# A change to a kernel

A Trainium2 kernel in raw Bass. Each change is traced through the code before it is run; then its result is given, and at the end why.

## The inputs

The reference program's inputs, by name, type and shape:

~~~text
L0_attn_x: float32 [8, 512, 128]
L0_attn_norm_w: float32 [128]
L0_attn_in_proj_w: float32 [772, 128]
L0_attn_conv_w: float32 [256, 1, 4]
L0_attn_conv_b: float32 [256]
L0_attn_A_log: float32 [4]
L0_attn_D: float32 [4]
L0_attn_dt_bias: float32 [4]
L0_attn_out_proj_w: float32 [128, 256]
L0_ffn_Wg: float32 [8, 128]
L0_ffn_W1: float32 [8, 512, 128]
L0_ffn_b1: float32 [8, 512]
L0_ffn_Wo: float32 [128, 256]
L0_ffn_bo: float32 [128]
L1_attn_ln_w: float32 [128]
L1_attn_ln_b: float32 [128]
L1_attn_Wh: float32 [128, 512]
L1_attn_bh: float32 [512]
L1_attn_Wqk: float32 [128, 128]
L1_attn_bqk: float32 [128]
L1_attn_qk_w: float32 [4, 128]
L1_attn_qk_b: float32 [4, 128]
L1_attn_rel_table: float32 [32]
L1_attn_Wout: float32 [256, 128]
L1_attn_bout: float32 [128]
L1_ffn_w_gate: int32 [384, 128]
L1_ffn_w_up: int32 [384, 128]
L1_ffn_w_down: int32 [128, 384]
~~~

## The kernel

This version passes the check below. Parts that the changes do not touch are left out, as marked.

~~~python
import concourse.bass as bass
from concourse import mybir
from contextlib import ExitStack
ALU = mybir.AluOpType
ACT = mybir.ActivationFunctionType
AX = mybir.AxisListType
F32 = mybir.dt.float32
F32R = mybir.dt.float32r
BF16 = mybir.dt.bfloat16
I32 = mybir.dt.int32
U32 = mybir.dt.uint32
P = 128
SEQS, TOK = 8, 512
CH = TOK // P
NT = SEQS * CH
HEADS, HD = 4, 64
INNER = HEADS * HD
EXPERTS, HID = 8, 256
# ... lines 19 to 24 left out
GCAP = tuple(n * TOK for n in GSEQS)
GTILES = tuple(2 * n // P + EXPERTS - 1 for n in GCAP)
GFIRST = (0, GTILES[0])
SLOTS = sum(GTILES)
# ... lines 29 to 37 left out
def build(nc, x_in, vectors, rows, in_wT, W1T, b1, squares, W4, b4, Wff, out):
    ctx = ExitStack()
    with ctx:
# ... lines 41 to 50 left out
        def bank(b):
            return ps[:, b, :]
        ident = sb("ident", [P, P])
# ... lines 54 to 98 left out
        z_cols, near, before = w_in[:, 0:TOK], w_in[:, TOK:TOK + P], w_in[:, TOK + P:TOK + 2 * P]
# ... lines 100 to 138 left out
        g_rows = [nc.dram_tensor(f"g_rows{g}", [GTILES[g] * P, HID], F32, kind="Internal").ap() for g in range(2)]
# ... lines 140 to 144 left out
        NC = NT * HEADS
        dt_t, ecum_t, etail_t, dec_t = (sb(n, [P, SEQS, CH, HEADS]) for n in ("dt_t", "ecum_t", "etail_t", "dec_t"))
        expA = sb("expA", [P, HEADS])
        parts = sb("parts", [P, NT, P], BF16)
# ... lines 149 to 241 left out
        slotT_made, slot_hi, slot_lo, h_made, tanh_made, g_made = (
# ... lines 243 to 271 left out
        QUADS = [(g, q) for g in range(2) for q in range((GTILES[g] + 3) // 4)]
        def quad_tiles(g, q):
            return range(4 * q, min(4 * q + 4, GTILES[g]))
        def quad_loads(n):
            return 16 * sum(len(quad_tiles(*QUADS[m])) for m in range(n % AHEAD, n + 1, AHEAD))
        def quad_end(n):
            g, q = QUADS[n]
            return GFIRST[g] + quad_tiles(g, q)[-1] + 1
        PAIRS = (max(GTILES) + 1) // 2
        def ring(g, j):
            return 2 * PAIRS * g + j
        def group(i):
            return 0 if i < SPLIT else 1
        def gseqs(g):
            return slice(g * SPLIT, SPLIT + g * (SEQS - SPLIT))
        def gate_at(step):
            return [(i, step - CH * (i + 1)) for i in range(SEQS)]
        def partsT_bank(b):
            return (bank(6)[0:HALF, 0:3 * P // 2], bank(7)[0:HALF, INNER:INNER + 3 * P // 2])[b].bitcast(BF16)
        def cum_own(b):
            return (bank(4)[:, 0:HALF], bank(7)[:, INNER:INNER + HALF])[b]
        def cum_all(b):
            return (bank(4)[:, HALF:2 * HALF], bank(7)[:, INNER + HALF:INNER + 2 * HALF])[b]
        def resB_done(engine, i):
            if i < 3:
                engine.wait_ge(resB_tile, (i + 1) * CH)
            else:
                engine.wait_ge(resB_made, i - 2)
        def z_ring(stage, i):
# ... lines 301 to 309 stand in the diff
        FIRST_Z = (2, 5)
        MOE_BANKS = (2, 7)
# ... lines 312 to 318 stand in the diff
                sp.dma_start(X[:].rearrange("p (j two) c d -> p j (two c) d", two=2)[:, j],
                             x_pairs[j].rearrange("(c p) d -> p c d", p=P)).then_inc(x_loaded, 16)
            def w1_pair(j):
                sp.dma_start(w1.rearrange("p (j two) n -> p j two n", two=2)[:, j],
                             w1_pairs[j].rearrange("e p n -> p e n")).then_inc(w1_loaded, 16)
            x_pairs = x_in.rearrange("(j two) t d -> j (two t) d", two=2)
            w1_pairs = W1T.rearrange("(j two) p n -> j two p n", two=2)
            def next_x(j):
                sp.wait_ge(x_loaded, 16 * j)
                x_pair(j)
            def next_w1(j):
                sp.wait_ge(w1_loaded, 16 * j)
                w1_pair(j)
            x_pair(0)
            for dst, src in ((columns[:], vectors), (w_in[:], in_wT), (shared[:], rows.to_broadcast([P, 296])),
                             (b1r, b1.rearrange("o (e n) -> (o e) n", e=EXPERTS))):
                sp.dma_start(dst, src).then_inc(early_loaded, 16)
            w1_pair(0)
            next_x(1)
            next_w1(1)
            next_x(2)
# ... lines 340 to 353 left out
            def decay_rows(b):
# ... lines 355 to 359 left out
                sp.dma_start(parts[0:3 * HEADS, b * NT // 2:(b + 1) * NT // 2, :],
# ... lines 361 to 372 left out
            def load_quad(n):
                g, q = QUADS[n]
# ... lines 375 to 384 left out
            def store_pair(g, j, many):
                r = ring(g, j)
                sp.wait_ge(g_made, GFIRST[g] + j + many)
# ... lines 388 to 392 left out
            for n, (g, q) in enumerate(QUADS):
                for j in quad_tiles(g, q):
                    if j % 2 == 1 or j == GTILES[g] - 1:
                        store_pair(g, j - j % 2, 1 + j % 2)
                    if j == min(4 * q + 2, GTILES[g] - 1) and n + AHEAD < len(QUADS):
                        if QUADS[n + AHEAD] == (1, 0):
# ... lines 399 to 409 left out
        def _(pool):
            pool.memset(ident[:], 0.0).then_inc(set_g, 1)
# ... lines 412 to 417 left out
            pool.affine_select(out=ident[:], in_=ident[:], compare_op=ALU.not_equal, fill=1.0, base=0,
# ... lines 419 to 426 left out
            pool.tensor_copy(identb[:], ident[:]).then_inc(consts, 1)
# ... lines 428 to 433 left out
            def power(stage, i):
                n = stage * SEQS + i
                k = 2 if stage == 2 else 1
                pool.wait_ge(zvar_made, n - SEQS + 1)
                pool.wait_ge(z_made, n * CH)
                pool.tensor_tensor(rstds[:, 0:k], vars_t[:, 0:k], mhalf[:, 0:k], ALU.pow).then_inc(zpow_made, 1)
            def res_power(stage, i):
                pool.wait_ge(rvar_made, RES_AT[stage, i] + 1)
                pool.tensor_tensor(rtemp[:, 0] if stage == 2 else res_rstd[:, i], rvar[:], mhalf[:, 0], ALU.pow)\
                    .then_inc(rpow_made, 1)
            def scatter(i, c):
                if c == 0 and i in (0, SPLIT):
                    pool.wait_ge(cleared[group(i)], 16 * (GROWS[group(i)] // CLEAR))
                pool.wait_ge(dest_made, i + 1)
                pool.wait_ge(z_made, (SEQS + i) * CH + c + 1)
                for k in range(2):
                    pool.indirect_dma_start(z_rows[group(i)], bass.IndirectOffsetOnAxis(ap=dest[:, i, k, c:c + 1], axis=0),
                                            Zr[i % 4][:, c], None).then_inc(scattered[i % 4], 16)
            def gather(t):
                i, c = divmod(t, CH)
                if t in (0, SPLIT * CH):
                    pool.wait_ge(back_made, group(i) + 1)
                    for k in range(4):
                        pool.wait_ge(slot_stored[k], 16 * (PAIRS // 4) * (group(i) + 1))
                if t >= CH:
                    pool.wait_ge(acc_made, t - CH + 1)
                for k in range(2):
                    pool.indirect_dma_start(got[:, c, k], None, g_rows[group(i)],
                                            bass.IndirectOffsetOnAxis(ap=back[:, i, k, c:c + 1], axis=0))\
                        .then_inc(gathered[c], 16)
            def gate(step, place):
                for i, at in gate_at(step):
                    if place == 0 and at == 2:
                        res_power(1, i)
                    if place == 0 and at == 4:
                        power(1, i)
                if place == 1:
                    for i, c in SCATTER_AT.get(step, ()):
                        scatter(i, c)
# ... lines 473 to 523 left out
            def late_dt(part):
# ... lines 525 to 534 left out
                if part == 3:
# ... lines 536 to 540 left out
                    step(pool.tensor_tensor(m[:, 7].rearrange("p (t h) -> p t h", h=HEADS),
                                            dt.rearrange("p (t h) -> p t h", h=HEADS),
                                            expA[:].unsqueeze(1).to_broadcast([P, NT // 2, HEADS]), ALU.mult))
# ... lines 544 to 561 left out
            def stepA(i, c, par, first=False, last=False):
                gate(i * CH + c, 0)
# ... lines 564 to 576 left out
                gate(i * CH + c, 1)
                if first:
                    late_dt(c)
            def gateA(t, c, par):
                pool.wait_ge(yf_made, 2 * t + 2)
                pool.wait_ge(gz_made, 2 * (t // CH) + 2)
                pool.tensor_tensor(yf[:, c % 2], yf[:, c % 2], gz[par][:, :, cols(c)], ALU.mult).then_inc(yg_made, 1)
            def stageA(i, par, first=False, last=False):
                for c in range(CH):
                    stepA(i, c, par, first, last)
            for k in range(1, 4):
                convA(0, k)
            stageA(0, 0, first=True)
            pool.wait_ge(rel_loaded, 16 * (P // GROUP))
            pool.affine_select(out=near, in_=near, compare_op=ALU.is_ge, fill=FAR, base=0,
                               pattern=[[1, P]], channel_multiplier=-1).then_inc(fillers, 1)
            stageA(1, 1)
            for n, (lo, w, hi) in enumerate(((w4_lo, w4s, w4_hi), (wff_lo, wff, wff_hi))):
                pool.wait_ge(set_a, n + 3)
                pool.tensor_tensor(lo[:], w[:], hi[:].bitcast(F32), ALU.subtract).then_inc(wlo_made, 1)
# ... lines 597 to 615 stand in the diff
                j = i + 2
                if i + 4 < SEQS:
                    gather((i + 4) * CH)
                    gather((i + 4) * CH + 1)
                power(2 + j // SEQS, j % SEQS)
                if i + 4 < SEQS:
                    gather((i + 4) * CH + 2)
                    gather((i + 4) * CH + 3)
                if i + 3 < SEQS:
                    res_power(2, i + 3)
                if i > 0:
                    res_power(3, i - 1)
                pool.wait_ge(cz_made, (i + 1) * CH)
                pool.tensor_tensor(z1[:], z1[:], bout_rows[:].unsqueeze(1).to_broadcast([P, CH, P]), ALU.add)\
                    .then_inc(czb_made, 1)
            for i in range(SEQS):
                stageC(i)
            power(3, 2)
            res_power(3, SEQS - 1)
            def lastD(i):
                pool.wait_ge(ladd_made, (i + 1) * CH)
                pool.tensor_tensor(X[:, i], X[:, i], last_add, ALU.add).then_inc(x_final, 1)
            def stageD(i, first=0, last=False):
                if not last and first < 2:
                    power(3, i + 2)
                if first < 1:
                    lastD(i - 2)
                if first < 2:
                    res_power(4, i - 1)
            for i in range(SEQS):
                stageD(i, first=max(2 - i, 0), last=i >= SEQS - 2)
            res_power(4, SEQS - 1)
            lastD(SEQS - 2)
        @block.scalar
        def _(act):
# ... lines 651 to 655 left out
            def z(stage, i, tiles=range(CH)):
                n = stage * SEQS + i
                if tiles[0] == 0:
# ... lines 659 to 664 left out
                    elif stage == 2 and i < 2:
# ... lines 666 to 681 left out
            def gate(step, place):
                for i, at in gate_at(step):
                    if place == 0 and at in (5, 6):
                        z(1, i, range(2 * at - 10, 2 * at - 8))
                    if place == 0 and at == 7:
                        act.wait_ge(z_cols_T, i + 1)
                        act.wait_ge(logits_made, i)
                        act.activation(z_cols, bank(7), ACT.Copy).then_inc(z_cols_made, 1)
# ... lines 690 to 695 left out
            for k in range(2):
                act.activation(one_hot[k], ident[0:EXPERTS, 4 * k:4 * k + 4].unsqueeze(2).to_broadcast([EXPERTS, 4, P]), ACT.Copy)\
# ... lines 698 to 748 left out
            def bcA(i, n, par):
# ... lines 750 to 753 left out
                elif not isinstance(i, int) or i > 0:
# ... lines 755 to 770 left out
            def stepA(i, c, par, first=False, last=False):
                if c < CH - 1:
                    decayA(i, c + 1)
                gate(i * CH + c, 0)
# ... lines 775 to 823 left out
                    act.wait_ge(h_made, quad_end(n - 2))
                act.activation(ZT_hi[n % 2][:], bank(4), ACT.Copy).then_inc(slot_hi, 1)
            def slot_tanh(n):
                act.wait_ge(h_made, n + 1)
                if n >= 4:
                    act.wait_ge(g_made, n - 3)
                act.activation(half_tanh[:, n % 4], bank(H_BANKS[n % 4])[:, HID:2 * HID], ACT.Tanh, scale=0.5).then_inc(tanh_made, 1)
            def accT_copy(t, b):
                act.wait_ge(accT_in_psum, t + 1)
                if t > 1:
                    act.wait_ge(moe_made, t - 1)
                act.activation(accT[:, t % 2], bank(b)[:, 0:HID].rearrange("p (k n) -> p k n", k=2), ACT.Copy)\
                    .then_inc(accT_made, 1)
            def weights_exp(g):
                act.wait_ge(below_made, 2 * (g + 1))
                act.activation(below[:, gseqs(g)], below[:, gseqs(g)], ACT.Exp).then_inc(gate_a, 1)
            slot_halves(0)
            for n, (g, q) in enumerate(QUADS):
                for j in quad_tiles(g, q):
                    if j == 4:
                        weights_exp(g)
# ... lines 845 to 855 stand in the diff
            def siluC(i, par, n):
                act.wait_ge(cproj_made, i * 5 + PROJ_AT[n] + 1)
                if n == 0:
                    act.wait_ge(var_made, i * 4)
                    act.activation(qkf[:], bank(2), ACT.Silu).then_inc(cact_made, 1)
                elif n in (1, 4):
                    k = 1 if n == 1 else 0
                    if not isinstance(i, int) or i > 0:
                        act.wait_ge(o_made, (i - 1) * 2)
                    act.activation(vt[par][:, 2 * k:2 * k + 2, :], bank(3 + k).rearrange("p (c n) -> p c n", c=2),
                                   ACT.Silu).then_inc(cact_made, 1)
                else:
                    if not isinstance(i, int) or i > 0:
                        act.wait_ge(og_made, (i - 1) * 2)
                    act.activation(gt[par][:, n - 2], bank(n - 2), ACT.Silu).then_inc(cact_made, 1)
            def kvC(i, c):
                act.wait_ge(kv_made, i * 3 + c + 1)
                act.wait_ge(o_made, i * 2)
                act.activation(kvs[:, c], bank(3)[:, 0:HID], ACT.Copy, scale=1.0 / GROUP).then_inc(kvs_made, 1)
            def siluD(i, m):
# ... lines 876 to 952 left out
        def _(dve):
# ... lines 954 to 957 left out
            def stats(stage, i):
                bn_stats(stage, i)
                bn_aggr(stage, i)
# ... lines 961 to 976 left out
            def bn_stats(stage, i):
                n = stage * SEQS + i
                dve.wait_ge(mv_made, n * CH)
                if stage > 0:
                    dve.wait_ge(x_new, n - SEQS + 1)
                for c in range(CH):
                    dve.bn_stats(stats_t[:, c], X[:, i, c]).then_inc(stats_made, 1)
            def bn_aggr(stage, i):
                n = stage * SEQS + i
                dve.wait_ge(stats_made, (n + 1) * CH)
                dve.wait_ge(scale_made, n)
                for c in range(CH):
                    dve.bn_aggr(mv[:, c], stats_t[:, c]).then_inc(mv_made, 1)
                if stage > 0:
                    dve.wait_ge(mv_made, (n + 1) * CH)
                    dve.wait_ge(zpow_made, n - SEQS)
                    ins = dve.tensor_scalar(vars_t[:, 0], mv[:, :, 1], LN_EPS, None, ALU.add)
                    if stage == 2:
                        ins = dve.tensor_scalar(vars_t[:, 1], mv[:, :, 1], 1.0 + LN_EPS, LN_EPS * LN_EPS, ALU.mult, ALU.add)
                    ins.then_inc(zvar_made, 1)
            def x_add(stage, i):
                n = RES_AT[stage, i]
                dve.wait_ge(rpow_made, n + 1)
                if stage == 2:
                    ln_op(dve.tensor_tensor(res_rstd[:, i], rtemp[:, 0], weight[:, i], ALU.mult))
                    dve.wait_ge(ln_step, steps_ln[0])
                for c in range(CH):
                    ins = dve.scalar_tensor_tensor(X[:, i, c], RES[:, i, c], res_rstd[:, i, c:c + 1], X[:, i, c],
                                                   ALU.mult, ALU.add)
                ins.then_inc(x_new, 1)
                constant(stage, i)
# ... lines 1008 to 1020 left out
            def rstats(stage, i):
                rbn_stats(stage, i)
                rbn_aggr(stage, i)
            def rbn_stats(stage, i):
                n = RES_AT[stage, i]
                dve.wait_ge(rmv_made, n * CH)
                if stage == 1:
                    dve.wait_ge(resA_made, (i + 1) * CH)
                elif stage == 2:
                    resB_done(dve, i)
                elif stage == 3:
                    dve.wait_ge(resC_made, i + 1)
                else:
                    dve.wait_ge(resD_made, i + 1)
                for c in range(CH):
                    dve.bn_stats(rstats_t[:, c], RES[:, i, c]).then_inc(rstats_made, 1)
            def rbn_aggr(stage, i):
                n = RES_AT[stage, i]
                dve.wait_ge(rstats_made, (n + 1) * CH)
                dve.wait_ge(rpow_made, n)
                for c in range(CH):
                    dve.bn_aggr(rmv[:, c], rstats_t[:, c]).then_inc(rmv_made, 1)
                dve.wait_ge(rmv_made, (n + 1) * CH)
                ln_op(dve.tensor_copy(means[:, stage - 1, i], rmv[:, :, 0]))
                if stage == 2:
                    ln_op(dve.tensor_tensor(wsquare[:, i], weight[:, i], weight[:, i], ALU.mult))
                    dve.wait_ge(ln_step, steps_ln[0])
                    ln_op(dve.tensor_tensor(wsquare[:, i], wsquare[:, i], rmv[:, :, 1], ALU.mult))
                    dve.wait_ge(ln_step, steps_ln[0])
                    dve.tensor_scalar(rvar[:], wsquare[:, i], LN_EPS, None, ALU.add).then_inc(rvar_made, 1)
                else:
                    dve.tensor_scalar(rvar[:], rmv[:, :, 1], LN_EPS, None, ALU.add).then_inc(rvar_made, 1)
# ... lines 1053 to 1056 left out
            def gate_logits(i, step):
                dve.wait_ge(YT_made, min(step, NT))
                dve.wait_ge(out_made, min(step - 1, NT))
# ... lines 1060 to 1103 left out
            def gate_rows(i, step):
                dve.wait_ge(YT_made, min(step, NT))
                dve.wait_ge(out_made, min(step - 1, NT))
# ... lines 1107 to 1119 left out
            def slot_table(g, part):
                T, done = GTILES[g], g * 15
# ... lines 1122 to 1147 left out
                elif part == 1:
# ... lines 1149 to 1169 left out
            def gate(step, place):
                for i, at in gate_at(step):
                    if place == 1 and at == 4:
                        scales(1, i)
                    if place == 1 and at == 8:
                        gate_logits(i, step)
                    if place == 2 and at == 8:
                        gate_picks(i)
                    if place == 2 and at == 9:
                        gate_rows(i, step)
                        gate_dests(i)
                    if place == 2 and at in (10, 11, 12) and i + 1 in (SPLIT, SEQS):
                        slot_table(group(i), at - 10)
                    if place == 2 and at == 1:
                        rstats(1, i)
                    if place == 2 and at == 2:
                        x_add(1, i)
                    if place == 2 and at == 3:
                        stats(1, i)
            dve.memset(credit[:, 1:2], 0.0).then_inc(hf_made, DCREDIT)
            def vars0(i):
                bn_aggr(0, i)
# ... lines 1192 to 1206 left out
            cb = lambda a: a.unsqueeze(1).to_broadcast([P, NT // 2, HEADS])
# ... lines 1208 to 1218 left out
            def dt_steps(part):
# ... lines 1220 to 1227 left out
                elif part == 1:
# ... lines 1229 to 1265 left out
            def stage0(i):
                if i + 2 < SEQS:
                    if i % 2 == 0:
                        dve.wait_ge(x_loaded, (i + 4) * 8)
                    bn_stats(0, i + 2)
# ... lines 1271 to 1286 left out
            bn_stats(0, 0)
# ... lines 1288 to 1291 left out
            bn_stats(0, 1)
# ... lines 1293 to 1344 left out
            def residA(t, i, c):
                dve.wait_ge(out_made, t + 1)
                dve.wait_ge(YT_made, min(t + 2, NT))
# ... lines 1348 to 1362 left out
            def stepA(i, c, par, first=False, last=False):
# ... lines 1364 to 1386 left out
                if t == NT - 1:
                    slot_rest(0)
                gate(t, 1)
# ... lines 1390 to 1398 left out
                gate(t, 2)
# ... lines 1400 to 1413 left out
            def slot_gate(n):
                dve.wait_ge(tanh_made, n + 1)
                r = ring(0, n) if n < GTILES[0] else ring(1, n - GTILES[0])
                if r > 7:
                    dve.wait_ge(slot_stored[r // 2 % 4], 16 * (r // 8))
                dve.scalar_tensor_tensor(slot_g[:, r % 8], half_tanh[:, n % 4], 1.0, bank(H_BANKS[n % 4])[:, 0:HID],
                                         ALU.add, ALU.mult).then_inc(g_made, 1)
# ... lines 1421 to 1426 left out
                                         ALU.mult, ALU.add).then_inc(acc_made, 1)
            def residB_tile(t):
                i, c = divmod(t, CH)
                dve.wait_ge(moe_made, t + 1)
                ins = dve.scalar_tensor_tensor(RES[:, i, c], bo_rows[:], both[:, i, c:c + 1], bank(MOE_BANKS[t % 2])[:, 0:P],
                                               ALU.mult, ALU.add)
                ins.then_inc(resB_tile, 1)
            def residB(i, b):
                dve.wait_ge(moe_made, (i + 1) * CH)
                for c in range(CH):
                    ins = dve.scalar_tensor_tensor(RES[:, i, c], bo_rows[:], both[:, i, c:c + 1], bank(b)[:, cols(c)],
                                                   ALU.mult, ALU.add)
                ins.then_inc(resB_made, 1)
            residA(NT - 2, SEQS - 1, CH - 2)
            yfA(NT - 1, CH - 1, 1, True)
            slot_gate(0)
            residA(NT - 1, SEQS - 1, CH - 1)
            for n, (g, q) in enumerate(QUADS):
                for j in quad_tiles(g, q):
                    if g == 0 and 0 < j and NT + j // 2 - 1 < GATE_END:
# ... lines 1447 to 1454 stand in the diff
                        expert_weights(g)
                    if GFIRST[g] + j > 0:
# ... lines 1457 to 1482 stand in the diff
                    dve.wait_ge(o_made, (i - 1) * 2)
                for k in (2, 0, 3, 1):
                    dve.tensor_scalar(qv[par][:, k], qkf[:], qkw[:, k:k + 1], qkb[:, k:k + 1], ALU.mult, ALU.add)\
                       .then_inc(var_made, 1)
            def residC(i):
                dve.wait_ge(czb_made, i + 1)
                dve.wait_ge(cout_made, i + 1)
                dve.tensor_tensor(RES[:, i], z1[:], bank(OUT_BANKS[i]).rearrange("p (c d) -> p c d", c=CH), ALU.add)\
                   .then_inc(resC_made, 1)
            def gatedD(i, m, par):
                dve.wait_ge(sg_made, i * 3 + m + 1)
                dve.scalar_tensor_tensor(hf[par][:, m], bank(UP_BANKS[m]), 1.0 / (127 * 127), sg[:, m],
                                         ALU.mult, ALU.mult).then_inc(hf_made, 1)
            def stageC(i, par, last=False):
                moe = i + 3 < SEQS
                t = (i + 3) * CH
                if moe:
                    combine(t)
                    combine(t + 1)
                quad = at[:, 0].rearrange("p (c i) -> p c i", c=CH)
# ... lines 1503 to 1521 left out
                x_add(2 + j // SEQS, j % SEQS)
                stats(2 + j // SEQS, j % SEQS)
                if i > 0:
                    residC(i - 1)
                if not last:
                    variants(i + 1, 1 - par)
                scales(2 + j // SEQS, j % SEQS)
                if moe:
                    residB(i + 3, 4)
                    rbn_stats(2, i + 3)
                if last:
                    for m in range(EARLY_D):
                        gatedD(0, m, 0)
                for half in range(2):
                    dve.wait_ge(o_made, i * 2 + half + 1)
                    dve.wait_ge(cact_made, i * 5 + 2 + half)
                    dve.wait_ge(cout_made, i)
                    dve.tensor_tensor(og[:, half], bank(6 + half), gt[par][:, half], ALU.mult).then_inc(og_made, 1)
                    if half == 0 and moe:
                        rbn_aggr(2, i + 3)
                if i > 0:
                    rstats(3, i - 1)
                if last:
# ... lines 1545 to 1551 stand in the diff
            gatedD(0, EARLY_D, 0)
            x_add(3, 2)
            stats(3, 2)
            residC(SEQS - 1)
            rstats(3, SEQS - 1)
            scales(3, 2)
            def lastD(i):
                dve.wait_ge(rpow_made, 3 * SEQS + i + 1)
                constant(4, i)
                dve.wait_ge(ln_step, steps_ln[0])
                dve.wait_ge(x_final, i)
                for c in range(CH):
                    dve.tensor_scalar(last_add[:, c], RES[:, i, c], res_rstd[:, i, c:c + 1], res_shift[:, i, c:c + 1],
                                      ALU.mult, ALU.add).then_inc(ladd_made, 1)
            def stageD(i, par, first=0, last=0):
                for m in range(3):
                    if m == 0 and first < 2 and last < 1:
                        x_add(3, i + 2)
                    if first < 1:
                        dve.wait_ge(dn_made, i - 1)
                    if first < 2:
# ... lines 1573 to 1581 left out
                if first < 2:
                    rstats(4, i - 1)
# ... lines 1584 to 1587 left out
            for half in range(2):
                dve.wait_ge(resD_made, SEQS + half)
                for c in (2 * half, 2 * half + 1):
                    dve.bn_stats(rstats_t[:, c], RES[:, i, c]).then_inc(rstats_made, 1)
                if half == 0:
                    lastD(SEQS - 2)
            rbn_aggr(4, i)
# ... lines 1595 to 1608 left out
        def _(pe):
# ... lines 1610 to 1614 left out
            def keep_busy(many, b):
                for k in range(many):
                    pe.matmul(bank(b).rearrange("p (k n) -> p k n", k=4), identb[:],
                              identb[:].unsqueeze(1).to_broadcast([P, 4, P]), start=True, stop=True)
            def zT(stage, i, free=None, value=0):
                pe.wait_ge(z_made, (stage * SEQS + i + 1) * CH)
                pe.wait_ge(lo_made, HI_AT[stage] + i)
                if free is not None:
                    pe.wait_ge(free, value)
                for c in range(CH):
                    ins = pe.transpose(bank(5)[:, cols(c)], Zr[z_ring(stage, i)][:, c], ident[:])
                ins.then_inc(zT_made, 1)
            def gate(step, place):
                for i, at in gate_at(step):
                    if place == at - 7 and at in (8, 9):
                        if step < NT:
                            pe.wait_ge(yf_made, 2 * (step - 1))
                        else:
                            pe.wait_ge(resA_made, NT)
                    if place == 2 and at == 9:
                        last = i + 1 in (SPLIT, SEQS)
# ... lines 1636 to 1643 stand in the diff
                        pe.matmul(rank.rearrange("p (c e) -> p c e", c=CH), onesb[:],
                                  counts[:, i].unsqueeze(1).to_broadcast([P, CH, EXPERTS]), start=False, stop=False,
                                  skip_group_check=True)
                        for c in range(CH - 1):
                            n = CH - 1 - c
                            ins = pe.matmul(rank[:, (c + 1) * EXPERTS:].rearrange("p (c e) -> p c e", c=n), onesb[:],
                                            pickb[:, c].unsqueeze(1).to_broadcast([P, n, EXPERTS]), start=False,
                                            stop=c == CH - 2 and not last, skip_group_check=True)
                        if last:
                            pe.matmul(total, onesb[:], counts[:, i], start=False, stop=False, skip_group_check=True)
                            for c in range(CH):
                                ins = pe.matmul(total, onesb[:], pickb[:, c], start=False, stop=c == CH - 1,
                                                skip_group_check=True)
                        ins.then_inc(rank_made, 1)
                    if place == 1 and at == 8:
                        pe.wait_ge(z_cols_made, i + 1)
                        pe.wait_ge(rk_read, i)
                        for c in range(CH):
                            ins = pe.matmul(bank(2)[:, 3 * P + c * EXPERTS:3 * P + (c + 1) * EXPERTS], z_cols[:, cols(c)],
                                            wg[:], start=True, stop=True, skip_group_check=True)
                        ins.then_inc(logits_made, 1)
                    if place == 0 and at == 7:
                        pe.wait_ge(z_made, (SEQS + i + 1) * CH)
                        pe.wait_ge(st_made, 3 * min(step // CH + 1, SEQS))
                        pe.wait_ge(z_cols_made, i)
                        for c in range(CH):
                            ins = pe.transpose(bank(7)[:, cols(c)], Zr[i % 4][:, c], ident[:])
                        ins.then_inc(z_cols_T, 1)
            def zt(par, c=None):
# ... lines 1673 to 1679 stand in the diff
                pe.matmul(cum_all(b), allneg, sm[b][:, 7], start=True, stop=True).then_inc(cum_in_psum, 1)
            def parts_T(b):
                pe.wait_ge(parts_made, 6 * b + 5)
                for q in range(3):
                    ins = pe.transpose(partsT_bank(b)[:, q * P:(q + 1) * P], cparts[b][:, q], identb[:])
                ins.then_inc(partsT_in_psum, 1)
            def stage0(i):
                if i > 0:
                    keep_busy(2, 6)
                zT(0, i)
                pe.wait_ge(w1_loaded, (i // 2 + 1) * 16)
                pe.wait_ge(early_loaded, 16 * NEARLY)
# ... lines 1692 to 1697 stand in the diff
                keep_busy(1 if i > 0 else 0, 6)
                pe.wait_ge(lo_made, i + 1)
                pe.wait_ge(wlo_made, 1)
                for c in range(CH):
                    dst = bank(2 + i // 4)[:, 0:2 * HALF].rearrange("p (s c r) -> p s c r", s=SEQS // 2, c=CH)[:, i % 4, c]
                    zh, zl = XT_hi[:, i, cols(c)], XT_lo[:, i, cols(c)]
                    pe.matmul(dst[:, 0:2 * HEADS], zh, w_dt[:].rearrange("p k h -> p (k h)"), start=True, stop=False,
                              skip_group_check=True)
                    ins = pe.matmul(dst[:, 0:HEADS], zl, w_dt[:, 0], start=False, stop=True, skip_group_check=True)
                ins.then_inc(dt_made, 1)
            for i in range(SEQS):
                stage0(i)
            def bias_products():
                pe.wait_ge(set_v, 2)
                pe.wait_ge(weights_loaded, 16 * NLOADS)
                pe.wait_ge(parts_made, 6)
                for dst, part in ((bank(7), slice(0, 512)), (bank(6)[:, 0:P], slice(512, 640))):
                    pe.matmul(dst, lnb_avg, w4[:, part], start=True, stop=False)
                    pe.matmul(dst, avgrow, b4r[:, part], start=False, stop=True)
                pe.matmul(bank(6)[:, P:P + EXPERTS], centre, wg[:], start=True, stop=True).then_inc(set_t, 1)
# ... lines 1718 to 1728 left out
            def chunk_in(i, c, par):
# ... lines 1730 to 1740 left out
                for half in range(2):
                    ins = pe.transpose(bank(3)[:, cols(half)], xc[par][:, half, cols(c)], ident[:])
                if c < CH - 1:
                    ins = pe.transpose(bank(3)[:, INNER:INNER + P], Bf[:, cols(c)], ident[:])
# ... lines 1745 to 1767 left out
            def yT_A(t, c):
                pe.wait_ge(y_made, t + 1)
                pe.wait_ge(yf_made, 2 * t)
                for half in range(2):
                    ins = pe.transpose(bank(2)[:, cols(half)], ytok[:, c % 2, cols(half)], ident[:])
                ins.then_inc(YT_made, 1)
            def slot_T(n):
                g, q = QUADS[n]
                pe.wait_ge(slot_loaded[n % AHEAD], quad_loads(n))
                pe.wait_ge(slot_lo, n)
                if n == 0:
                    pe.wait_ge(E_made, NT)
                tiles = quad_tiles(g, q)
                for j in tiles:
                    ins = pe.transpose(bank(4)[:, cols(j % 4)], slot_z[n % AHEAD][:, j % 4], ident[:])
                ins.then_inc(slotT_made, 1)
            def stepA(i, c, par, first=False, last=False):
# ... lines 1785 to 1787 left out
                gate(t, 0)
                if t == NT - 1:
# ... lines 1790 to 1818 left out
                gate(t, 1)
                gate(t, 2)
# ... lines 1821 to 1851 left out
            def slot_h(n, quad, j, expert):
                if n == 0:
                    pe.wait_ge(gz_made, 2 * SEQS)
                elif n == 2:
                    pe.wait_ge(dtx_made, NT)
                    pe.wait_ge(btok_made, 3 * SEQS)
                elif n == 3:
                    pe.wait_ge(M_made, NT)
                elif n > 3:
                    pe.wait_ge(g_made, n - 3)
# ... lines 1862 to 1867 left out
            def accT_B(t, b):
# ... lines 1869 to 1871 left out
                for h in range(2):
                    ins = pe.transpose(bank(b)[:, cols(h)], acc[:, t % CH, cols(h)], ident[:])
                ins.then_inc(accT_in_psum, 1)
            def moe_out(t, b):
                pe.wait_ge(accT_made, t + 1)
                if t == 0:
                    pe.wait_ge(resA_made, NT)
# ... lines 1879 to 1885 left out
                    ins = pe.matmul(bank(b)[:, cols(at)], accT[:, t % 2, h], w_o[:, h], start=h == 0, stop=h == 1)
                ins.then_inc(moe_made, 1)
            for n, (g, q) in enumerate(QUADS):
                tiles = quad_tiles(g, q)
                if q == 0:
                    pe.wait_ge(table_made, g + 1)
                _, experts = nc.values_load_multi_w_load_instructions(
                    tile_expert[0:1, g, tiles[0]:tiles[0] + len(tiles)], engines=[mybir.EngineType.PE], min_val=0,
                    max_val=512 * (EXPERTS - 1), skip_runtime_bounds_check_because=IN_RANGE)
                for j in tiles:
                    if g == 0 and 0 < j and NT + j // 2 - 1 < GATE_END:
                        if j % 2 == 0:
                            gate(NT + j // 2 - 1, 0)
                            gate(NT + j // 2 - 1, 1)
                        elif j > 2:
                            gate(NT + j // 2 - 1, 2)
                    slot_h(GFIRST[g] + j, n, j, experts[j - 4 * q])
                    if g == 0 and j == 0:
                        outA(NT - 2, CH - 2)
                        yT_A(NT - 1, CH - 1)
# ... lines 1906 to 1912 stand in the diff
                    if g == 1 and j - 2 in MOE_AT:
                        accT_B(MOE_AT.index(j - 2), 6)
            def w4p(a, b):
                return w4_hi[:, a:b], w4_lo[:, a:b]
            def projC(i, par, n):
                pe.wait_ge(lo_made, 1 + (SEQS + i))
                if n == 0:
                    pe.wait_ge(lkt_made, i)
                    if i == 0:
                        pe.wait_ge(resB_tile, 3 * CH - 1)
                    ins = split3(bank(2), w4p(512, 640), zt(par))
                elif n in (1, 4):
                    pe.wait_ge(cact_made, i * 5)
                    if n == 1 and i > 0:
                        resB_done(pe, min(i + 2, SEQS - 1))
                    if n == 1 and i > 1 and OUT_BANKS[i - 2] == 4:
                        pe.wait_ge(resC_made, i - 1)
                    if n == 4:
                        pe.wait_ge(kvs_made, i * 3)
                    k = 1 if n == 1 else 0
# ... lines 1933 to 1959 left out
            def stageC(i, par, last=False):
# ... lines 1961 to 1975 left out
                for c in range(CH):
                    ins = pe.transpose(bank(2)[:, cols(c)], q[:, 3, cols(c)], ident[:])
# ... lines 1978 to 2021 left out
            zT(2, 0, g_made, SLOTS - 2)
# ... lines 2023 to 2100 left out
~~~

## The check

Each version is built for the chip and then run in the instruction-level simulator with its race detector on. The run must end, and the outputs must be finite and agree with the reference within bounds. A version can fail by a data race, a semaphore race, a deadlock, NaN or inf, wrong values, a read of memory that it has not written, or a refusal by the build. The simulator fills memory that was never written with NaN and refuses most reads of bytes that still belong to an earlier tile.

## Change 1, to the kernel above

~~~diff
--- before.py
+++ after.py
@@ -301,9 +301,9 @@
             return {0: 0, 1: i % 4, 2: i % 2, 3: 0}[stage]
         SCATTER_AT = {14: ((0, 0),), 15: ((0, 1),), 16: ((0, 2),), 18: ((0, 3), (1, 0)), 19: ((1, 1),), 20: ((1, 2),),
                       22: ((1, 3), (2, 0)), 23: ((2, 1),), 24: ((2, 2),), 26: ((2, 3), (3, 0)), 27: ((3, 1),),
-                      28: ((3, 2), (3, 3)), 30: ((4, 0),), 31: ((4, 1),), 32: ((4, 2), (4, 3)),
-                      34: ((5, 0), (5, 1)), 36: ((5, 2), (5, 3)), 38: ((6, 0), (6, 1)), 39: ((6, 2), (6, 3)),
-                      42: ((7, 0), (7, 1)), 43: ((7, 2), (7, 3))}
+                      28: ((3, 2), (3, 3)), 30: ((4, 0),), 31: ((4, 1),)}
+        SCATTER_TILE = ((4, 2, 0), (4, 3, 2), (5, 0, 5), (5, 1, 9), (5, 2, 11), (5, 3, 13), (6, 0, 15), (6, 1, 17),
+                        (6, 2, 19), (6, 3, 21), (7, 0, 23), (7, 1, 25), (7, 2, 27), (7, 3, 29))
         GATE_END = CH * SEQS + 13
         H_BANKS = (0, 1, 3, 5)
         LATE_CUM, LATE_ROWS = 5, 9
@@ -312,7 +312,7 @@
         OUT_BANKS = [5, 5, 5, 5, 4, 4, 5, 5]
         GATE_BANKS, UP_BANKS = (0, 4, 3), (1, 2, 6)
         EARLY_D = 2
-        MOE_AT = (14, 16, 18, 20, 22, 24, 26, 28, 30, 32, 33, 34)
+        MOE_AT = (8, 10, 12, 14, 16, 18, 20, 22, 24, 26, 28, 30)
         @block.sync
         def _(sp):
             def x_pair(j):
@@ -597,19 +597,22 @@
             for i in range(2, SEQS):
                 stageA(i, i % 2, last=i == SEQS - 1)
             gateA(NT - 1, CH - 1, 1)
-            for step in range(NT, GATE_END):
-                gate(step, 0)
-                gate(step, 1)
-            for t in range(2 * CH + 3):
+            for i, c, tile in SCATTER_TILE:
+                pool.wait_ge(g_made, tile + 1)
+                scatter(i, c)
+                if (i, c) == (4, 3):
+                    res_power(1, SEQS - 1)
+                if (i, c) == (5, 0):
+                    power(1, SEQS - 1)
+            for t in range(4 * CH):
+                pool.wait_ge(g_made, GTILES[0] + 2 * t + 2)
                 gather(t)
-            res_power(2, 0)
-            gather(3 * CH - 1)
-            gather(3 * CH)
-            power(2, 0)
-            gather(3 * CH + 1)
-            gather(3 * CH + 2)
-            gather(3 * CH + 3)
-            res_power(2, 1)
+                if t == 9:
+                    res_power(2, 0)
+                if t == 12:
+                    power(2, 0)
+                if t == 14:
+                    res_power(2, 1)
             power(2, 1)
             res_power(2, 2)
             def stageC(i):
@@ -845,11 +848,11 @@
                     if g == 0 and 0 < j and j % 2 == 0 and NT + j // 2 - 1 < GATE_END:
                         gate(NT + j // 2 - 1, 0)
                     slot_tanh(GFIRST[g] + j)
-                    if j % 4 == 1 and n + 1 < len(QUADS):
+                    if j % 4 == 0 and n + 1 < len(QUADS):
                         slot_halves(n + 1)
                     if g == 1 and j - 2 in MOE_AT:
                         accT_copy(MOE_AT.index(j - 2), 6)
-                    if g == 1 and j == 34:
+                    if g == 1 and j == 30:
                         z(2, 0)
             hi(2, 0, ZT_hi[0][:], h_made, quad_end(len(QUADS) - 2))
             set_of(ACT.Silu)
@@ -1447,8 +1450,6 @@
                         if j % 2 == 0:
                             gate(NT + j // 2 - 1, 0)
                             gate(NT + j // 2 - 1, 1)
-                        elif j > 2:
-                            gate(NT + j // 2 - 1, 2)
                     if j == 3:
                         below_top(g)
                     if j == 6:
@@ -1457,26 +1458,25 @@
                         slot_gate(GFIRST[g] + j)
                     if j % 4 == 1 and n + 1 < len(QUADS):
                         slot_rest(n + 1)
+                    if g == 0 and 2 < j and j % 2 == 1 and NT + j // 2 - 1 < GATE_END:
+                        gate(NT + j // 2 - 1, 2)
                     if g == 1 and j in MOE_AT:
                         combine(MOE_AT.index(j))
                     if g == 1 and j - 5 in MOE_AT:
                         residB_tile(MOE_AT.index(j - 5))
-                    if g == 1 and j in (26, 34):
-                        rbn_stats(2, (j - 26) // 8)
-                    if g == 1 and j in (27, 35):
-                        rbn_aggr(2, (j - 27) // 8)
-                    if g == 1 and j in (30, 37):
-                        x_add(2, (j - 30) // 7)
-                    if g == 1 and j == 31:
-                        bn_stats(2, 0)
-                    if g == 1 and j == 32:
-                        bn_aggr(2, 0)
-                    if g == 1 and j == 33:
+                    if g == 1 and j in (20, 28, 36):
+                        rbn_stats(2, (j - 20) // 8)
+                    if g == 1 and j in (21, 29, 37):
+                        rbn_aggr(2, (j - 21) // 8)
+                    if g == 1 and j in (24, 33):
+                        x_add(2, (j - 24) // 9)
+                    if g == 1 and j in (25, 34):
+                        bn_stats(2, (j - 25) // 9)
+                    if g == 1 and j in (26, 35):
+                        bn_aggr(2, (j - 26) // 9)
+                    if g == 1 and j == 29:
                         scales(2, 0)
             lo(2, 0, ZT_lo[0][:], ZT_hi[0][:])
-            bn_stats(2, 1)
-            residB_tile(3 * CH - 1)
-            bn_aggr(2, 1)
             def variants(i, par):
                 dve.wait_ge(cact_made, i * 5 + 1)
                 if not isinstance(i, int) or i > 0:
@@ -1545,7 +1545,6 @@
                     lo(3, 1, ZT_lo[1][:], ZT_hi[1][:])
             variants(0, 0)
             scales(2, 1)
-            rstats(2, 2)
             dve.wait_ge(fillers, 7)
             for i in range(SEQS):
                 stageC(i, i % 2, last=i == SEQS - 1)
@@ -1636,8 +1635,9 @@
                         rank = bank(2)[:, 3 * P:3 * P + CH * EXPERTS]
                         total = bank(2)[:, 3 * P + CH * EXPERTS:3 * P + (CH + 1) * EXPERTS]
                         pe.wait_ge(lg_read, i + 1)
-                        for k in range(5):
-                            pe.matmul(bank(2)[:, 3 * P:4 * P], ident[:], ident[:], start=True, stop=True)
+                        if step < NT:
+                            for k in range(5):
+                                pe.matmul(bank(2)[:, 3 * P:4 * P], ident[:], ident[:], start=True, stop=True)
                         pe.wait_ge(pick_made, i + 1)
                         pe.matmul(rank, earlier[:], pickb[:].rearrange("p c e -> p (c e)"), start=True, stop=False,
                                   skip_group_check=True)
@@ -1673,7 +1673,7 @@
                 part = slice(0, TOK) if c is None else cols(c)
                 return ZT_hi[par][:, part], ZT_lo[par][:, part]
             pe.wait_ge(consts, 5)
-            keep_busy(22, 6)
+            keep_busy(30, 6)
             def dt_cum(b):
                 pe.wait_ge(*((step_v, 17), (step_p, 19))[b])
                 pe.matmul(cum_own(b), cumneg, sm[b][:, 7], start=True, stop=True).then_inc(cum_in_psum, 1)
@@ -1692,6 +1692,8 @@
                 if i > 1:
                     pe.wait_ge(w1lo_made, i - 1)
                 pe.matmul(bank(i % 2), centre, w1[:, i, :], start=True, stop=False)
+                if i == 0:
+                    keep_busy(9, 6)
                 pe.wait_ge(bias_made, 5)
                 pe.matmul(bank(i % 2), one_hot[i // 4][:, i % 4], b1_hi, start=False, stop=False)
                 pe.matmul(bank(i % 2), one_hot[i // 4][:, i % 4], b1_lo, start=False, stop=True).then_inc(fold_made, 1)
@@ -1906,7 +1908,7 @@
                     if g == 0 and j == 1:
                         pe.wait_ge(resA_made, NT - 1)
                         outA(NT - 1, CH - 1)
-                    if j % 4 == 1 and n + 1 < len(QUADS):
+                    if j % 4 == 0 and n + 1 < len(QUADS):
                         slot_T(n + 1)
                     if g == 1 and j - 4 in MOE_AT:
                         moe_out(MOE_AT.index(j - 4), MOE_BANKS[MOE_AT.index(j - 4) % 2])
~~~

### Trace

1. Hunks in order.
 - SCATTER_AT loses steps 32 to 43. SCATTER_TILE lists 14 scatters (4,2) to (7,3), each with a tile number.
 - MOE_AT starts at 8 and ends at 30, in steps of 2.
 - Pool: the loop `for step in range(NT, GATE_END): gate(step, 0); gate(step, 1)` goes. In its place come scatters paced by g_made, `res_power(1, SEQS-1)`, `power(1, SEQS-1)`, and gathers paced by g_made.
 - ACT: slot_halves moves to j % 4 == 0, and z(2,0) to j == 30.
 - DVE: gate place 2 moves behind slot_gate. The stage-2 statistics move to new j. The tail bn_stats(2,1), residB_tile(11), bn_aggr(2,1) and rstats(2,2) go.
 - PE: warm matmuls in bank 2 only for step < NT; keep_busy 22 becomes 30; nine more in bank 6 in stage0; slot_T at j % 4 == 0.

2. Constants. CH = 4, SEQS = 8, NT = 32, GATE_END = 45. Lines 19 to 24 are left out, so SPLIT is not printed. The old code put residB_tile(11) behind the tile loop: MOE_AT[11] + 5 = 39. That fits GTILES[1] = 39, which is 8·4 + 7, hence SPLIT = 4, GFIRST[1] = 39, SLOTS = 78.

3. SCATTER_AT and SCATTER_TILE. Does each (i, c) still occur once? The table ends with (4,0) at step 30 and (4,1) at step 31, both inside stageA's steps 0 to 31. The new tuple has (4,2), (4,3) and all of 5, 6, 7. The scatter set is complete. For (5,0,5) the wait is g_made >= 6, then dest_made >= 6. gate_dests(5) runs at step 4·6 + 9 = 33, place 2, so j = 5, after slot_gate(5); nothing there needs Pool to be further on. For i = 7 the step is 41, j = 21, before tile 23.

4. The removed Pool gate loop did more than scatter. What else did `gate(step, 0)` issue for step >= 32? Its lines are `if place == 0 and at == 2: res_power(1, i)` and `if place == 0 and at == 4: power(1, i)`, with at = step - 4(i + 1).
 - res_power: step = 4(i+1) + 2. i = 6 gives 30, in stageA. i = 7 gives 34, in the removed loop.
 - power: step = 4(i+1) + 4. i = 0 gives 8, i = 5 gives 28, i = 6 gives 32, i = 7 gives 36.
 So the loop issued three calls: power(1,6) at step 32, res_power(1,7) at 34, power(1,7) at 36. The last step of stageA is 7·4 + 3 = 31, so step 32 never comes from `gate(i * CH + c, 0)`.

5. Does the new code issue power(1,6)? It has `if (i, c) == (4, 3): res_power(1, SEQS - 1)` and `if (i, c) == (5, 0): power(1, SEQS - 1)`, both for i = 7. The following powers are power(2,0), power(2,1) and the stage-2 and 3 ones. No printed line calls power(1,6). Could an omitted Pool line call it? Omitted lines are the same in both versions, and the old version already called it at step 32, so a second call would have added one to zpow_made before. The call is gone.

6. Who needs that increment? zpow_made is raised in `power` by `.then_inc(zpow_made, 1)`. In stageA, i = 0..5 give 6 increments. On DVE, stats(1,7) runs bn_aggr with n = 15: `dve.wait_ge(zpow_made, n - SEQS)`, that is zpow_made >= 7. Only after it does `ins.then_inc(zvar_made, 1)` bring zvar_made to 8. On Pool the next power is power(1,7): `pool.wait_ge(zvar_made, n - SEQS + 1)`, that is zvar_made >= 8.
 So Pool would need DVE's eighth zvar_made before its seventh zpow_made, and DVE needs the seventh zpow_made before its eighth zvar_made. Each waits for the other.

7. Is DVE's stop reached earlier? gate(32, 1) runs on DVE at j = 2 of group 0 and has `if place == 1 and at == 4: scales(1, i)` with i = 6. The body of scales is left out, so its wait is not seen. If it does not stop there, DVE goes on: j = 5 has rstats(1,7) at step 33, j = 7 has x_add(1,7), and j = 9 has stats(1,7) at step 35, where the printed wait stops it.
 Does Pool get as far as power(1,7)? If DVE runs to j = 5, g_made reaches 6, (5,0) is issued and Pool stops on zvar_made. If scales stops DVE at j = 2, before slot_gate(2), g_made is 2, and `pool.wait_ge(g_made, tile + 1)` for (4,3,2) needs 3: Pool stops there. Both ways end with no progress.

8. Could another increment free zpow_made? The later power(2,0) stands behind the same Pool waits in program order, so it cannot run. The Trainium skill, on debugging hangs, names an unsatisfiable set of semaphore waits as a usual cause of a hang; this is one.

9. The remaining places, briefly.
 - Gathers: gather(t) waits g_made >= 41 + 2t, slot_gate at j = 2t + 1, while combine(t) stands at j = 8 + 2t. acc_made >= t - 3 is combine(t - 4) at j = 2t. For t = 15: g_made 71, and combine(11) at j = 30. No cycle.
 - Stage 2: rbn_stats(2,0) at j = 20 follows residB_tile(3) at 14 + 5 = 19; at 28, tile 7 was at 27; at 36, tile 11 at 35. rstats(2,2) is thus replaced by j = 36 and 37.
 - x_add(2,0) at j = 24 needs res_power(2,0), issued behind gather(9), which waits for j = 19. scales(2,0) at j = 29 needs power(2,0) behind gather(12), which waits for j = 25. x_add(2,1) at j = 33 needs res_power(2,1) behind gather(14), which waits for j = 29. All precede.
 - PE slot_T(n+1) follows slot_h of the same j and waits on slot_lo >= n + 1, so bank 4's former readers through slot_rest are waited for. slot_halves(1) on ACT stands behind slot_tanh(0), whose PE work is already issued.
 - keep_busy(9, 6) stands between two matmuls accumulating in bank 0, but writes bank 6. By the Trainium skill's page on PSUM, `start` clears bits only in the bank written, so bank 0 keeps its sum.
 - The bank-2 warm matmuls wrote values that the following `start=True` replaces; dropping them for step >= NT removes no wait.

10. Weighing. The missing power(1,6) stops Pool and DVE on every schedule, in the first group of tiles, before the moved gathers and stage-2 statistics are reached. None of the other moves traced gave a fault. The forecast is a deadlock: DVE waiting on zpow_made at 7 while Pool waits on zvar_made or g_made.

Verdict before the run: it deadlocks (chance of passing: 3 in 100).

### Result

The version deadlocked.

~~~text
DeadlockException: Deadlock detected!
simulate(): machine quiescent with 16 timeline(s) still parked — deadlock:
  Core 0: DVE waits for PL, PL waits for DVE.
  Core 0: DVE is stuck at I-4713 (EventSemaphore, just before kernel.py:973): zpow (Sem212) is 6 and must be >= 7. PL I-1212 (TensorTensor, kernel.py:439) would add 1, but comes 12 instructions after I-1192, where PL is stuck; 16 more instructions would add to it.
  Core 0: PL is stuck at I-1192 (EventSemaphore, just before kernel.py:450): S_g (Sem221) is 2 and must be >= 3. DVE I-4718 (TensorScalarPtr, kernel.py:1422) would add 1, but comes 3 instructions after I-4713, where DVE is stuck; 75 more instructions would add to it.
  Core 0: PE is stuck at I-8300 (Matmult, kernel.py:1642): G_pick (Sem187) is 5 and must be >= 6. DVE I-4739 (TensorTensor, kernel.py:1081) would add 1, but comes 18 instructions after I-4713, where DVE is stuck; 2 more ins
~~~

## Trying a fix

Steps 4 to 6 found it: power(1, 6) is gone. The message has zpow at 6 needing 7, likely in scales(1, 6), step 7's earlier stop, and Pool at S_g 2 needing 3. PE's cut line follows. The call must precede tile 2's wait.

~~~diff
--- before.py
+++ after.py
@@ -598,4 +598,5 @@
                 stageA(i, i % 2, last=i == SEQS - 1)
             gateA(NT - 1, CH - 1, 1)
+            power(1, SEQS - 2)
             for i, c, tile in SCATTER_TILE:
                 pool.wait_ge(g_made, tile + 1)
~~~

power(1, 6) needs zvar_made at 7, from stats(1, 6) at step 31, and z_made at 56, from z(1, 5) by step 30; neither needs a tile wait. It stands where step 32 put it, so zpow_made reaches 7 before j == 2. The calls for i = 7 then follow j == 5 and j == 9. The main risk is a hidden fault in the earlier gathers, stage-2 statistics or slot transposes, whose helpers are partly left out. Chance of passing: 85 in 100.

The patched version passed the check.

The passing run confirms that the restored call breaks the wait cycle and that no second fault lay behind it in this check; the patched version was not run on a chip. The patch cures the fault and gives up nothing of the change. No hunk was tested alone. The forecast's "zpow_made reaches 7 before j == 2" is too strong: DVE may arrive first and wait. That the stop is in `scales` rests on left-out lines.

## Why change 1 failed

The rule that decides the case comes from the code and the message: two engines stop for good when the increment that each waits for is queued behind the other's wait. Before the change, `gate(32, 0)` in the removed Pool loop issued `power(1, 6)` with no wait on g_made in front of it in that loop. The change drops that call and adds only the calls for `i = 7`, so the seventh increment of zpow_made becomes that of `power(1, 7)`. It stands behind Pool's wait for g_made at 3, and DVE waits for it before `slot_gate(2)`.

A chip would hang too: the Trainium skill on debugging hangs names unsatisfiable semaphore waits as a cause; not run.

The trace in hindsight. The forecast was right. Step 4 decided it by listing the calls that the removed loop made, and step 5 by finding no `power(1, 6)` left; step 7's second branch is the one that happened.

Step 3 is false in "nothing there needs Pool to be further on": before DVE reaches j = 5 it must pass the wait at j = 2, likely in `scales(1, 6)`, which needs an increment that Pool has not given.

Step 7 left `scales` open because its body is not printed; the message settles that DVE stops before `slot_gate(2)`, and not at `stats(1, 7)`. Step 2 inferred SLOTS = 78; the message's 2 + 1 + 75 confirms it. Step 9's closures rest mostly on printed waits, but the bodies of `scales` and `slot_rest` are left out; the pass of the patched version is consistent with them. Step 9 goes too far in saying that the following `start=True` replaces what the warm matmuls wrote: they wrote 128 columns of bank 2, and the `rank` matmul with `start=True` overwrites only 32 of them. It has no part in the deadlock.

To carry over. When a loop of generic gate calls is replaced by hand-picked calls, list every call the loop made for each step and index, and check that each counted semaphore still gets all its increments before the waits that need them.
